# A change to a kernel

A Trainium2 kernel in raw Bass. Each change is traced through the code before it is run; then its result is given, and at the end why.

## The inputs

From the reference program:

~~~python
kernel_name = 'mk_seq_postln_d1_jaxref_r8_bbc902'
_drawn_inputs = setup_inputs
def setup_inputs(seed: int=0):
    np.random.seed(seed)
    _w = jnp.asarray
    def _L0_attn_setup():
        import jax, jax.numpy as jnp
        import numpy as np
        B, N, D = (4, 256, 128)
        H, HD = (16, 64)
        MAX_SEQ = 512
        INNER = H * HD
        def _rope_tables(n, head_dim):
            inv_freq = 1.0 / 10000.0 ** (jnp.arange(0, head_dim, 2, dtype=jnp.float32) / head_dim)
            pos = jnp.arange(n, dtype=jnp.float32)
            ang = pos[:, None] * inv_freq[None, :]
            return (jnp.sin(ang), jnp.cos(ang))
        key = jax.random.key(seed)
        ks = jax.random.split(key, 5)
        s = 0.02
        return {'x': jax.random.normal(ks[0], (B, N, D), dtype=jnp.float32), 'ln_gamma': jnp.ones((D,), jnp.float32), 'ln_beta': jnp.zeros((D,), jnp.float32), 'w_qkv': jax.random.normal(ks[1], (D, 3 * INNER), dtype=jnp.float32) * s, 'w_out': jax.random.normal(ks[2], (INNER, D), dtype=jnp.float32) * s, 'b_out': jnp.zeros((D,), jnp.float32)}
    _L0_attn_in = _L0_attn_setup()
    def _L0_ffn_setup():
        import jax, jax.numpy as jnp
        import numpy as np
        TOPK = 4
        key = jax.random.key(seed)
        ks = jax.random.split(key, 9)
        B, T, D = (4, 256, 128)
        E, H = (32, 128)
        HS = H * TOPK
        s = lambda k, shape, fan: jax.random.normal(k, shape, dtype=jnp.float32) / np.sqrt(fan)
        return {'x': jax.random.normal(ks[0], (B, T, D), dtype=jnp.float32), 'router_w': s(ks[1], (E, D), D), 'router_bias': jnp.zeros((E,), dtype=jnp.float32), 'gate_w': s(ks[2], (E, H, D), D), 'up_w': s(ks[3], (E, H, D), D), 'down_w': s(ks[4], (E, D, H), H), 'sgate_w': s(ks[5], (HS, D), D), 'sup_w': s(ks[6], (HS, D), D), 'sdown_w': s(ks[7], (D, HS), HS)}
    _L0_ffn_in = _L0_ffn_setup()
    _d = {'L0_attn_x': _L0_attn_in['x'], 'L0_attn_ln_gamma': _L0_attn_in['ln_gamma'], 'L0_attn_ln_beta': _L0_attn_in['ln_beta'], 'L0_attn_w_qkv': _L0_attn_in['w_qkv'], 'L0_attn_w_out': _L0_attn_in['w_out'], 'L0_attn_b_out': _L0_attn_in['b_out'], 'L0_ffn_router_w': _L0_ffn_in['router_w'], 'L0_ffn_router_bias': _L0_ffn_in['router_bias'], 'L0_ffn_gate_w': _L0_ffn_in['gate_w'], 'L0_ffn_up_w': _L0_ffn_in['up_w'], 'L0_ffn_down_w': _L0_ffn_in['down_w'], 'L0_ffn_sgate_w': _L0_ffn_in['sgate_w'], 'L0_ffn_sup_w': _L0_ffn_in['sup_w'], 'L0_ffn_sdown_w': _L0_ffn_in['sdown_w']}
    _x0 = _d['L0_attn_x']
    _d['L0_attn_x'] = jax.random.normal(jax.random.fold_in(jax.random.key(seed), 1), (4, 512, 128), dtype=_x0.dtype)
    del _x0
    return _d
def setup_inputs(seed=0):
    import zlib
    import numpy as np
    out = dict(_drawn_inputs(seed))
    spreads = {'L0_attn_ln_gamma': (1.0, 0.2),
     'L0_attn_ln_beta': (0.0, 0.1),
     'L0_attn_b_out': (0.0, 0.1),
     'L0_ffn_router_bias': (0.0, 0.1)}
    factors = {}
    for name, (base, spread) in spreads.items():
        noise = np.random.default_rng([zlib.crc32(name.encode()), seed]).standard_normal(out[name].shape)
        drawn = base * np.exp(spread * noise) if base else spread * noise
        out[name] = jnp.asarray(drawn.astype(out[name].dtype))
    for name, factor in factors.items():
        out[name] = (out[name] * factor).astype(out[name].dtype)
    return out
~~~

## The kernel

This version passes the check below. Parts that the changes do not touch are left out, as marked.

~~~python
from contextlib import ExitStack
import numpy as np
import concourse.bass as bass
from concourse import mybir
F32 = mybir.dt.float32
F32R = mybir.dt.float32r
ALU = mybir.AluOpType
ACT = mybir.ActivationFunctionType
AX_X = mybir.AxisListType.X
P = 128
BATCH, SEQ, D = 4, 512, 128
HEADS, HEAD_DIM = 16, 64
TILES = SEQ // P
PAIRS = HEADS // 2
HEAD_SLOTS = BATCH * HEADS
EXPERTS, HIDDEN, TOP_K = 32, 128, 4
SHARED = 4
BLOCKS = EXPERTS + SHARED
ITEMS = BLOCKS * BATCH
EPS = 1e-5
HALF = HEAD_DIM // 2
def positive(eng, sem, value):
    if not isinstance(value, int) or value > 0:
        eng.wait_ge(sem, value)
def run_slots(eng, slot, total, early, late):
    turns = total // 8
    for n in range(-early, 8):
        slot(n // 8, n % 8, lambda k, n=n: 0 <= n + k < total)
    with eng.Fori(1, turns - 1) as h:
        for r in range(8):
            slot(h, r, lambda k: True)
    for n in range(total - 8, total + late):
        slot(n // 8, n % 8, lambda k, n=n: 0 <= n + k < total)
def layer_program(nc, x, gamma, beta, wqkv, wout, bout, rope, router_w, router_b, ffn_w, out):
    with ExitStack() as ctx:
        def sb(name, shape, dt=F32):
            return ctx.enter_context(nc.sbuf_tensor(name, shape, dt))
        def sem(name):
            return ctx.enter_context(nc.semaphore(name))
        psum = ctx.enter_context(nc.psum_tensor("psum", [P, 8, 512], F32))
# ... lines 41 to 58 left out
        wqkv_raw = sb("wqkv_raw", [P, 3, P])
        wqkv_hi = sb("wqkv_hi", [P, 3, P], F32R)
        wqkv_lo = sb("wqkv_lo", [P, 3, P], F32R)
        wout_raw = sb("wout_raw", [P, 2, D])
        wout_hi = sb("wout_hi", [P, 2, D], F32R)
        wout_lo = sb("wout_lo", [P, 2, D], F32R)
        qk_flat = sb("qk_flat", [P, 2, SEQ])
        qk_swap = sb("qk_swap", [P, 2, SEQ])
        qk_hi = sb("qk_hi", [P, 2, SEQ], F32R)
        qk_lo = sb("qk_lo", [P, 2, SEQ], F32R)
        stacks = sb("stacks", [P, 2, 2, 3, SEQ], F32R)
        v_flat = sb("v_flat", [P, SEQ])
# ... lines 71 to 73 left out
        inv_sum = sb("inv_sum", [P, 4, TILES])
        probs = sb("probs", [P, 4, TILES, SEQ])
# ... lines 76 to 81 left out
        SENT = EXPERTS + 4
# ... lines 83 to 94 left out
        hidden_w = probs[:, 2, 0:2, :]
        hidden_hi = probsT_hi[:, 0:2, :]
# ... lines 97 to 112 left out
        resid_done = sem("resid_done")
        out_done = sem("out_done")
        wqkv_in = sem("wqkv_in")
        wout_in = sem("wout_in")
        wq_staged = [sem(f"wqkv_staged{m}") for m in range(3)]
        wo_staged = sem("wo_staged")
        wq_step = sem("wq_step")
        q_projected, k_projected, v_projected = sem("q_projected"), sem("k_projected"), sem("v_projected")
        q_flat_done, k_flat_done, v_flat_done = sem("q_flat_done"), sem("k_flat_done"), sem("v_flat_done")
        swapped = [sem("q_swapped"), sem("k_swapped")]
        rope_step = sem("rope_step")
        rotated = [sem("q_rotated"), sem("k_rotated")]
        stacked = [sem("q_stacked"), sem("k_stacked")]
        v_turned = sem("v_turned")
        v_hi_done, v_lo_done = sem("v_hi_done"), sem("v_lo_done")
        scored = sem("scored")
        maxed = sem("maxed")
        exped = sem("exped")
        inverted = sem("inverted")
        normalised = sem("normalised")
# ... lines 133 to 153 left out
        hidden_w_done = sem("hidden_w_done")
        hidden_hi_done, hidden_lo_done = sem("hidden_hi_done"), sem("hidden_lo_done")
        downed = sem("downed")
# ... lines 157 to 159 left out
        CONSTS = 16 * 7
        block = ctx.enter_context(nc.Block())
        def tiles_of(b):
            return slice(TILES * b, TILES * (b + 1))
        @block.sync
        def _(sp):
            for b in range(BATCH):
                sp.dma_start(x_tok[:, tiles_of(b), :], x_dram[:, b, :, :]).then_inc(x_in[b], 16)
                if b == 0:
                    sp.dma_start(wqkv_raw[:], wqkv[:, 0, :, :]).then_inc(wqkv_in, 16)
                    sp.dma_start(wout_raw[:], wout[:, 0, :, :]).then_inc(wout_in, 16)
            sp.dma_start(gamma_c[:], gamma).then_inc(consts_in, 16)
            sp.dma_start(beta_c[:], beta).then_inc(consts_in, 16)
            sp.dma_start(rope_sb[:], rope).then_inc(consts_in, 16)
            sp.dma_start(bout_row[:], bout).then_inc(consts_in, 16)
            sp.dma_start(rbias_row[:], router_b).then_inc(consts_in, 16)
            sp.dma_start(router_sb[:], router_w).then_inc(consts_in, 16)
            sp.dma_start(ffn_raw[:], ffn_w[:, 0:2, :, :]).then_inc(consts_in, 16)
            def value(v):
                if not isinstance(v, int):
                    sp.compute_val(v)
                return v
            def wait_all(*waits):
                for s, v in [(s, value(v)) for s, v in waits]:
                    positive(sp, s, v)
            def swap(m, done, w):
                wait_all((done, w + 1), (rotated[m], w))
                for piece in range(4):
                    src = HALF * piece
                    dst = HALF * (piece ^ 1)
                    sp.dma_start(qk_swap[dst:dst + HALF, m, :], qk_flat[src:src + HALF, m, :])\
                        .then_inc(swapped[m], 16)
            def stack(m, w, buf):
                wait_all((rotated[m], w + 1), (scored, 8 * w - 8))
                for s in range(2):
                    rows = slice(HEAD_DIM * s, HEAD_DIM * (s + 1))
                    top, low = slice(0, HEAD_DIM), slice(HEAD_DIM, P)
                    moves = [(stacks[top, buf, s, m, :], qk_hi), (stacks[low, buf, s, m, :], qk_lo)]
                    if m == 1:
                        moves += [(stacks[top, buf, s, 2, :], qk_lo), (stacks[low, buf, s, 2, :], qk_hi)]
                    for dst, src in moves:
                        sp.dma_start(dst.bitcast(F32), src[rows, m, :].bitcast(F32)).then_inc(stacked[m], 16)
            def slot(h, r, live):
                if r % 2 == 1 and live(3):
                    swap(0, q_flat_done, 4 * h + (r + 3) // 2)
                if r % 2 == 0 and live(2):
                    w, buf = 4 * h + (r + 2) // 2, (r + 2) // 2 % 2
                    swap(1, k_flat_done, w)
                    stack(0, w, buf)
                    stack(1, w, buf)
                if r == 0 and live(8):
                    nxt = value(h + 1)
                    for m in range(3):
                        sp.wait_ge(wq_staged[m], nxt)
                    sp.dma_start(wqkv_raw[:], wqkv[:, bass.ds(nxt, 1), :, :].rearrange("p a m n -> p (a m) n"))\
                        .then_inc(wqkv_in, 16)
                if r == 5 and live(0) and live(3):
                    nxt = value(h + 1)
                    sp.wait_ge(wo_staged, nxt)
                    sp.dma_start(wout_raw[:], wout[:, bass.ds(nxt, 1), :, :].rearrange("p a m n -> p (a m) n"))\
                        .then_inc(wout_in, 16)
            run_slots(sp, slot, HEAD_SLOTS, 3, 3)
            for par in range(2):
                sp.wait_ge(ffn_staged, par + 1)
                sp.dma_start(ffn_raw[:, par, :, :], ffn_w[:, 2 + par, :, :]).then_inc(ffn_in[par], 16)
            with sp.Fori(1, BLOCKS // 2 - 1) as h:
                for par in range(2):
                    block_no, count = value(2 * h + (2 + par)), value(2 * h + (par + 1))
                    sp.wait_ge(ffn_staged, count)
                    sp.dma_start(ffn_raw[:, par, :, :],
                                 ffn_w[:, bass.ds(block_no, 1), :, :].rearrange("p a m n -> p (a m) n"))\
                        .then_inc(ffn_in[par], 16)
            for b in range(BATCH):
                sp.wait_ge(normed, 2 * BATCH + b + 1)
                sp.dma_start(out_dram[:, b, :, :], sum_tok[:, tiles_of(b), :]).then_inc(out_done, 16)
            sp.wait_ge(out_done, 16 * BATCH)
        @block.tensor
        def _(pe):
            def three(dst, w_hi, w_lo, m_hi, m_lo, start=True, stop=True):
                nc.tensor.matmul(dst, w_lo, m_hi, start=start, stop=False)
                nc.tensor.matmul(dst, w_hi, m_lo, start=False, stop=False)
                return nc.tensor.matmul(dst, w_hi, m_hi, start=False, stop=stop)
            def turn_normed(norm):
                for b in range(BATCH):
                    pe.wait_ge(normed, BATCH * norm + b + 1)
                    for i in range(TILES):
                        mm = nc.tensor.transpose(psum[:, b, i * P:(i + 1) * P], sum_tok[:, TILES * b + i, :], ident[:])
                    mm.then_inc(norm_turned, 1)
            def turn_back(b):
                for i in range(TILES):
                    mm = nc.tensor.transpose(psum[:, 4 + b, i * P:(i + 1) * P], yT[:, b, i * P:(i + 1) * P], ident[:])
                mm.then_inc(back_turned, 1)
# ... lines 252 to 254 left out
            def slot(h, r, live):
                t = 8 * h + r
                for q in range(TILES):
                    c = 4 * t + q
                    if live(-2):
                        if q == 0:
                            pe.wait_ge(normalised, t - 1)
                        positive(pe, probsT_lo_done, c - 8 - 1)
                        for i in range(TILES):
                            mm = nc.tensor.transpose(psum[:, 2 + q % 2, i * P:(i + 1) * P],
                                                     probs[:, (r - 2) % 4, i, q * P:(q + 1) * P], ident[:])
                        mm.then_inc(probs_turned, 1)
                    if live(0):
                        if q == 0 and r % 2 == 0:
                            w = 4 * h + r // 2
                            pe.wait_ge(stacked[0], 64 * w + 64)
                            pe.wait_ge(stacked[1], 128 * w + 128)
                        positive(pe, exped, c - 1)
                        st = stacks[:, r // 2 % 2, r % 2]
# ... lines 274 to 278 left out
                    if live(-back):
                        j, rr = (q + 2) % 4, (r - back) % 8
                        pe.wait_ge(probsT_lo_done, c - 10 + 1)
                        if j == 0:
                            positive(pe, headT_lo_done, t - back - 1)
                            pair = 4 * h + (r - back) // 2
                            pe.wait_ge(v_lo_done, pair + 1)
                        lhs = v_parts[:, rr // 2, rr % 2, j, :]
                        dst = psum[:, 4 + rr % 2, :]
                        nc.tensor.matmul(dst, lhs, probsT_lo[:, j, :], start=(j == 0), stop=False)
                        nc.tensor.matmul(dst, lhs, probsT_hi[:, j, :], start=False, stop=(j == 3))\
                            .then_inc(mixed, 1)
                    if r % 2 == 1 and live(3):
                        b = (r + 3) // 2 % 4
                        w = 4 * h + (r + 3) // 2
                        if q == 1:
                            positive(pe, v_lo_done, w)
                            pe.wait_ge(wq_staged[0], h + 1 + (r + 3) // 8)
                            three(psum[:, 6, :], wqkv_hi[:, 0, :], wqkv_lo[:, 0, :], xT_hi[:, b, :],
                                  xT_lo[:, b, :]).then_inc(q_projected, 1)
                        if q == 3:
                            pe.wait_ge(q_flat_done, w + 1)
                            pe.wait_ge(wq_staged[1], h + 1 + (r + 3) // 8)
                            three(psum[:, 6, :], wqkv_hi[:, 1, :], wqkv_lo[:, 1, :], xT_hi[:, b, :],
                                  xT_lo[:, b, :]).then_inc(k_projected, 1)
                    if r % 2 == 0 and live(2):
                        b = (r + 2) // 2 % 4
                        w = 4 * h + (r + 2) // 2
                        if q == 1:
                            pe.wait_ge(k_flat_done, w + 1)
                            pe.wait_ge(wq_staged[2], h + 1 + (r + 2) // 8)
                            three(psum[:, 6, :], wqkv_hi[:, 2, :], wqkv_lo[:, 2, :], xT_hi[:, b, :],
                                  xT_lo[:, b, :]).then_inc(v_projected, 1)
                        if q == 3:
                            pe.wait_ge(v_flat_done, w + 1)
                            for i in range(TILES):
                                mm = nc.tensor.transpose(psum[:, 6, i * P:(i + 1) * P],
                                                         v_flat[:, i * P:(i + 1) * P], ident[:])
                            mm.then_inc(v_turned, 1)
                    if q == 3 and live(-3):
                        s = (r - 3) % 2
                        pe.wait_ge(headT_lo_done, t - 3 + 1)
                        pe.wait_ge(wo_staged, h + 1 + (r - 3) // 8)
                        if s == 0:
                            pe.wait_ge(y_added, BATCH + 4 * h + (r - 3) // 2)
                        three(psum[:, 7, :], wout_hi[:, s, :], wout_lo[:, s, :], headT_hi[:, s, :],
                              headT_lo[:, s, :], start=(s == 0), stop=(s == 1)).then_inc(head_projected, 1)
            run_slots(pe, slot, HEAD_SLOTS, 3, 3)
            pe.wait_ge(y_added, BATCH + HEAD_SLOTS // 2)
            for b in range(BATCH):
                turn_back(b)
            turn_normed(1)
            pe.wait_ge(summed, BATCH)
            pe.wait_ge(xT_done, 2 * BATCH)
# ... lines 333 to 340 left out
            for b in range(BATCH):
# ... lines 342 to 344 left out
                mm.then_inc(weights_turned, 1)
            def ffn_slot(h, r, live):
                k, par, b = 8 * h + r, r // 4, r % 4
                if live(0):
                    if b == 0:
                        pe.wait_ge(ffn_staged, 2 * h + par + 1)
                    positive(pe, silu_done, k)
                    three(psum[:, 4, :], ffn_hi[:, par, 0, :], ffn_lo[:, par, 0, :], xT_hi[:, b, :],
                          xT_lo[:, b, :]).then_inc(gated, 1)
                    positive(pe, hidden_done, k)
                    three(psum[:, 5, :], ffn_hi[:, par, 1, :], ffn_lo[:, par, 1, :], xT_hi[:, b, :],
                          xT_lo[:, b, :]).then_inc(upped, 1)
                    if isinstance(k, int) and k < BATCH:
                        pe.wait_ge(weightsT_done, BATCH)
                    positive(pe, hidden_w_done, k)
                    nc.tensor.matmul(psum[:, 6, :], pick_wide[:, par, :], weightsT[:, b, :],
                                     start=True, stop=True).then_inc(spread, 1)
                if live(-2):
                    r2 = (r - 2) % 8
                    par2, b2 = r2 // 4, r2 % 4
                    first = isinstance(k, int) and k - 2 < BATCH
                    last = isinstance(k, int) and k - 2 >= ITEMS - BATCH
                    pe.wait_ge(hidden_lo_done, k - 2 + 1)
                    three(psum[:, b2, :], ffn_hi[:, par2, 2, :], ffn_lo[:, par2, 2, :], hidden_hi[:, r2 % 2, :],
                          hidden_lo[:, r2 % 2, :], start=first, stop=last).then_inc(downed, 1)
            run_slots(pe, ffn_slot, ITEMS, 0, 2)
            pe.wait_ge(hidden_w_done, ITEMS)
            for b in range(BATCH):
                pe.wait_ge(ffn_y_out, b + 1)
                turn_back(b)
        @block.scalar
        def _(act):
            def norm_std(norm):
                for b in range(BATCH):
                    act.wait_ge(var_done, BATCH * norm + b + 1)
                    if norm == 0 and b == 0:
                        act.wait_ge(eps_set, 1)
                    nc.scalar.activation(std[:, tiles_of(b), :], mean_var[:, tiles_of(b), 1:2], ACT.Sqrt,
                                         bias=eps_c[:, 0:1]).then_inc(std_done, 1)
            def high_parts(norm):
                for b in range(BATCH):
                    act.wait_ge(xT_done, BATCH * norm + b + 1)
                    nc.scalar.activation(xT_hi[:, b, :], xT[:, b, :], ACT.Copy).then_inc(xT_hi_done, 1)
            norm_std(0)
            high_parts(0)
            def slot(h, r, live):
                t = 8 * h + r
                for q in range(TILES):
                    c = 4 * t + q
                    if live(-2):
                        act.wait_ge(probs_turned, c - 8 + 1)
                        positive(act, mixed, c - 8 - 3)
                        nc.scalar.activation(probsT_hi[:, q, :], psum[:, 2 + q % 2, :], ACT.Copy)\
                            .then_inc(probsT_hi_done, 1)
                    if live(0):
                        act.wait_ge(maxed, c + 1)
                        if q == 0:
                            positive(act, probs_turned, 4 * t - 12)
                        nc.scalar.activation(probs[:, r % 4, q, :], psum[:, q % 2, :], ACT.Exp,
                                             bias=neg_max[:, r % 4, q:q + 1],
                                             accum_out=row_sum[:, r % 4, q:q + 1]).then_inc(exped, 1)
                    if q == 1 and live(-3):
                        act.wait_ge(mixed, 4 * t - 8)
                        positive(act, head_projected, t - 3 - 1)
                        nc.scalar.activation(headT_hi[:, (r - 3) % 2, :], psum[:, 4 + (r - 3) % 2, :], ACT.Copy)\
                            .then_inc(headT_hi_done, 1)
                    if r % 2 == 1 and q == 2 and live(3):
                        w = 4 * h + (r + 3) // 2
                        act.wait_ge(q_projected, w + 1)
                        positive(act, rotated[0], w)
                        nc.scalar.activation(qk_flat[:, 0, :], psum[:, 6, :], ACT.Copy).then_inc(q_flat_done, 1)
                    if r % 2 == 0 and live(2):
                        w = 4 * h + (r + 2) // 2
                        if q == 0:
                            act.wait_ge(k_projected, w + 1)
                            positive(act, rotated[1], w)
                            nc.scalar.activation(qk_flat[:, 1, :], psum[:, 6, :], ACT.Copy)\
                                .then_inc(k_flat_done, 1)
                        if q == 2:
                            act.wait_ge(v_projected, w + 1)
                            positive(act, v_turned, w)
                            nc.scalar.activation(v_flat[:], psum[:, 6, :], ACT.Copy).then_inc(v_flat_done, 1)
                    if r % 2 == 1 and q == 0 and live(1):
                        w, buf = 4 * h + (r + 1) // 2, (r + 1) // 2 % 4
                        act.wait_ge(v_turned, w + 1)
                        positive(act, mixed, 8 * w - 24)
                        nc.scalar.activation(
                            v_parts[:, buf, :, :, 0:HEAD_DIM].rearrange("p s i d -> p i s d"),
                            psum[:, 6, :].rearrange("p (i s d) -> p i s d", i=TILES, s=2),
                            ACT.Copy).then_inc(v_hi_done, 1)
            run_slots(act, slot, HEAD_SLOTS, 3, 3)
            norm_std(1)
            for b in range(BATCH):
                act.wait_ge(norm_turned, BATCH + b + 1)
                nc.scalar.activation(xT[:, b, :], psum[:, b, :], ACT.Copy).then_inc(xT_done, 1)
            high_parts(1)
            act.wait_ge(r_step, 3)
            nc.scalar.activation(scores_r[:, :, 0:EXPERTS], logits[:], ACT.Exp).then_inc(r_exp, 1)
            for b in range(BATCH):
                act.wait_ge(weights_turned, b + 1)
                nc.scalar.activation(weightsT[:, b, :], psum[:, b, :], ACT.Copy).then_inc(weightsT_copied, 1)
            def ffn_slot(h, r, live):
                if live(0):
                    k = 8 * h + r
                    act.wait_ge(gated, k + 1)
                    positive(act, hidden_done, k - 1)
                    nc.scalar.activation(silu[:, r % 2, :], psum[:, 4, :], ACT.Silu).then_inc(silu_done, 1)
                    act.wait_ge(hidden_w_done, k + 1)
                    positive(act, downed, k - 1)
                    nc.scalar.activation(hidden_hi[:, r % 2, :], hidden_w[:, r % 2, :], ACT.Copy)\
                        .then_inc(hidden_hi_done, 1)
            run_slots(act, ffn_slot, ITEMS, 0, 0)
            for b in range(BATCH):
                act.wait_ge(downed, ITEMS - BATCH + b + 1)
                nc.scalar.activation(yT[:, b, :], psum[:, b, :], ACT.Copy).then_inc(ffn_y_out, 1)
            norm_std(2)
        @block.vector
        def _(dve):
            def norm_stats(norm, b):
                for n in range(TILES * b, TILES * (b + 1)):
                    ins = nc.vector.bn_stats(stats[:, n, :], (x_tok if norm == 0 else sum_tok)[:, n, :])
                ins.then_inc(stats_done, 1)
                dve.wait_ge(stats_done, BATCH * norm + b + 1)
                for n in range(TILES * b, TILES * (b + 1)):
                    ins = nc.vector.bn_aggr(mean_var[:, n, :], stats[:, n, :])
                ins.then_inc(var_done, 1)
            def norm_apply(norm, b):
                dve.wait_ge(std_done, BATCH * norm + b + 1)
                nc.vector.reciprocal(std[:, tiles_of(b), :], std[:, tiles_of(b), :]).then_inc(rstd_done, 1)
                dve.wait_ge(rstd_done, BATCH * norm + b + 1)
                for n in range(TILES * b, TILES * (b + 1)):
                    ins = nc.vector.tensor_scalar(sum_tok[:, n, :], (x_tok if norm == 0 else sum_tok)[:, n, :],
                                                  mean_var[:, n, 0:1], std[:, n, :], ALU.subtract, ALU.mult)
                ins.then_inc(normed, 1)
            def add_back(norm, b):
                dve.wait_ge(back_turned, BATCH * (norm - 1) + b + 1)
                nc.vector.tensor_tensor(sum_tok[:, tiles_of(b), :],
                                        psum[:, 4 + b, :].rearrange("p (i d) -> p i d", i=TILES),
                                        x_tok[:, tiles_of(b), :], ALU.add).then_inc(summed, 1)
                dve.wait_ge(summed, BATCH * (norm - 1) + b + 1)
            nc.vector.memset(eps_c[:], EPS).then_inc(eps_set, 1)
# ... lines 486 to 491 left out
            for b in range(BATCH):
                dve.wait_ge(norm_turned, b + 1)
                nc.vector.tensor_scalar(xT[:, b, :], psum[:, b, :], gamma_c[:, 0:1], beta_c[:, 0:1],
                                        ALU.mult, ALU.add).then_inc(xT_done, 1)
            for b in range(BATCH):
                dve.wait_ge(xT_hi_done, b + 1)
# ... lines 498 to 501 left out
            def slot(h, r, live):
                t = 8 * h + r
                for q in range(TILES):
                    c = 4 * t + q
                    if live(0):
                        dve.wait_ge(scored, c + 1)
                        if q == 0:
                            positive(dve, exped, 4 * t - 12)
                        nc.vector.tensor_reduce(neg_max[:, r % 4, q:q + 1], psum[:, q % 2, :], AX_X, ALU.max,
                                                negate=True).then_inc(maxed, 1)
                    if live(-2):
                        dve.wait_ge(probsT_hi_done, c - 8 + 1)
                        nc.vector.tensor_tensor(probsT_lo[:, q, :], psum[:, 2 + q % 2, :],
                                                probsT_hi[:, q, :].bitcast(F32), ALU.subtract)\
                            .then_inc(probsT_lo_done, 1)
                    if q == 0 and live(-1):
                        dve.wait_ge(exped, 4 * t)
                        positive(dve, normalised, t - 4)
                        nc.vector.reciprocal(inv_sum[:, (r - 1) % 4, :], row_sum[:, (r - 1) % 4, :])\
                            .then_inc(inverted, 1)
                    if q == 0 and r % 2 == 1 and live(1):
                        w, buf = 4 * h + (r + 1) // 2, (r + 1) // 2 % 4
                        dve.wait_ge(v_hi_done, w + 1)
                        for s in range(2):
                            ins = nc.vector.tensor_tensor(
                                v_parts[:, buf, s, :, HEAD_DIM:P],
                                psum[:, 6, :].rearrange("p (i s d) -> p i s d", i=TILES, s=2)[:, :, s, :],
                                v_parts[:, buf, s, :, 0:HEAD_DIM].bitcast(F32), ALU.subtract)
                        ins.then_inc(v_lo_done, 1)
                    if q == 2 and live(-3):
                        dve.wait_ge(headT_hi_done, t - 3 + 1)
                        nc.vector.tensor_tensor(headT_lo[:, (r - 3) % 2, :], psum[:, 4 + (r - 3) % 2, :],
                                                headT_hi[:, (r - 3) % 2, :].bitcast(F32), ALU.subtract)\
                            .then_inc(headT_lo_done, 1)
                    if q == 3 and r % 2 == 0 and live(-3):
                        w, b = 4 * h + (r - 3) // 2, (r - 3) // 2 % 4
                        dve.wait_ge(head_projected, 2 * w + 2)
                        dve.wait_ge(y_added, w + 1)
                        nc.vector.tensor_tensor(yT[:, b, :], psum[:, 7, :], yT[:, b, :], ALU.add)\
                            .then_inc(y_added, 1)
            run_slots(dve, slot, HEAD_SLOTS, 3, 3)
            dve.wait_ge(resid_done, 1)
            for b in range(BATCH):
                add_back(1, b)
                norm_stats(1, b)
            for b in range(BATCH):
                norm_apply(1, b)
# ... lines 549 to 553 left out
            def chain(ins):
                step[0] += 1
                ins.then_inc(r_step, 1)
                dve.wait_ge(r_step, step[0])
            def wide(v):
                return v.rearrange("p (n a) -> p n a", a=1).broadcast_to([P, 16, EXPERTS])
# ... lines 560 to 593 left out
            def ffn_slot(h, r, live):
                k = 8 * h + r
                if live(0):
                    dve.wait_ge(silu_done, k + 1)
                    dve.wait_ge(upped, k + 1)
                    nc.vector.tensor_tensor(hidden[:, r % 2, :], psum[:, 5, :], silu[:, r % 2, :], ALU.mult)\
                        .then_inc(hidden_done, 1)
                    dve.wait_ge(spread, k + 1)
                    dve.wait_ge(hidden_done, k + 1)
                    positive(dve, hidden_lo_done, k - 1)
                    nc.vector.tensor_tensor(hidden_w[:, r % 2, :], psum[:, 6, :], hidden[:, r % 2, :], ALU.mult)\
                        .then_inc(hidden_w_done, 1)
# ... lines 606 to 612 left out
        def _(pool):
            nc.gpsimd.memset(ident[:], 0.0).then_inc(ident_step, 1)
            pool.wait_ge(ident_step, 1)
            nc.gpsimd.affine_select(out=ident[:], in_=ident[:], compare_op=ALU.not_equal, fill=1.0, base=0,
                                    pattern=[[-1, P]], channel_multiplier=1).then_inc(ident_step, 1)
            picks = [0]
            def pick_chain(ins):
                picks[0] += 1
                ins.then_inc(pick_step, 1)
                pool.wait_ge(pick_step, picks[0])
            pick_chain(nc.gpsimd.memset(pick[:], 0.0))
            for first in (0, EXPERTS):
# ... lines 625 to 627 left out
            pick_chain(nc.gpsimd.affine_select(out=pick[:, EXPERTS:BLOCKS], in_=pick[:, EXPERTS:BLOCKS],
                                               compare_op=ALU.not_equal, fill=1.0, base=-2 * EXPERTS,
                                               pattern=[[0, SHARED]], channel_multiplier=1))
            nc.gpsimd.memset(scores_r[:, :, EXPERTS:SENT], -1.0).then_inc(r_sent, 1)
            pick_chain(nc.gpsimd.memset(ones_c[:], 1.0))
            rope_n, wq_n, ffn_n = [0], [0], [0]
            def split(hi, lo, raw, step, base, beside=None):
                one = ones_c[:, 0:1]
                if len(raw.shape) == 3:
                    one = one.rearrange("p (a b) -> p a b", a=1)
                nc.gpsimd.tensor_tensor(hi, raw, one.broadcast_to(list(raw.shape)), ALU.mult).then_inc(step, 1)
                if beside:
                    beside()
                pool.wait_ge(step, base + 1)
                return nc.gpsimd.tensor_tensor(lo, raw, hi.bitcast(F32), ALU.subtract)
            def stage_qkv(m, n):
                pool.wait_ge(wqkv_in, 16 * n + 16)
                used = (q_projected, k_projected, v_projected)[m]
                positive(pool, used, 4 * n)
                split(wqkv_hi[:, m, :], wqkv_lo[:, m, :], wqkv_raw[:, m, :], wq_step, 4 * n + m)\
                    .then_inc(wq_staged[m], 1)
            def stage_out(n):
                pool.wait_ge(wout_in, 16 * n + 16)
                positive(pool, head_projected, 8 * n)
                split(wout_hi[:], wout_lo[:], wout_raw[:], wq_step, 4 * n + 3).then_inc(wo_staged, 1)
            def rotate(m, w):
                done = (q_flat_done, k_flat_done)[m]
                pool.wait_ge(done, w + 1)
                pool.wait_ge(swapped[m], 64 * w + 64)
                base = 6 * w + 3 * m
                nc.gpsimd.tensor_tensor(qk_flat[:, m, :], qk_flat[:, m, :], rope_sb[:, m, 0, :], ALU.mult)
                nc.gpsimd.tensor_tensor(qk_swap[:, m, :], qk_swap[:, m, :], rope_sb[:, m, 1, :], ALU.mult)\
                    .then_inc(rope_step, 2)
                pool.wait_ge(rope_step, base + 2)
                positive(pool, stacked[m], (64 + 64 * m) * w)
                nc.gpsimd.tensor_tensor(qk_hi[:, m, :], qk_flat[:, m, :], qk_swap[:, m, :], ALU.add)
                nc.gpsimd.tensor_tensor(qk_flat[:, m, :], qk_flat[:, m, :], qk_swap[:, m, :], ALU.add)\
                    .then_inc(rope_step, 1)
                pool.wait_ge(rope_step, base + 3)
                nc.gpsimd.tensor_tensor(qk_lo[:, m, :], qk_flat[:, m, :], qk_hi[:, m, :].bitcast(F32),
                                        ALU.subtract).then_inc(rotated[m], 1)
            for m in range(3):
                stage_qkv(m, 0)
            stage_out(0)
            pool.wait_ge(consts_in, CONSTS)
            def slot(h, r, live):
                t = 8 * h + r
                if live(-1):
                    pool.wait_ge(inverted, t)
                    buf = (r - 1) % 4
                    nc.gpsimd.tensor_tensor(probs[:, buf, :, :], probs[:, buf, :, :],
                                            inv_sum[:, buf, :].rearrange("p (i a) -> p i a", a=1)
                                            .broadcast_to([P, TILES, SEQ]), ALU.mult).then_inc(normalised, 1)
                if r % 2 == 0 and live(2):
                    w = 4 * h + (r + 2) // 2
                    rotate(0, w)
                    rotate(1, w)
                if r == 4 and live(8 - 4):
                    stage_qkv(0, h + 1)
                    stage_qkv(1, h + 1)
                    stage_qkv(2, h + 1)
                if r == 3 and live(0) and (not isinstance(h, int) or h >= 1):
                    stage_out(h)
            run_slots(pool, slot, HEAD_SLOTS, 3, 3)
            pool.wait_ge(consts_in, CONSTS)
            nc.gpsimd.tensor_tensor(x_tok[:], x_tok[:], bout_row[:].rearrange("p (a d) -> p a d", a=1)
                                    .broadcast_to([P, BATCH * TILES, D]), ALU.add).then_inc(resid_done, 1)
            pool.wait_ge(probs_turned, 4 * HEAD_SLOTS)
            nc.gpsimd.memset(weights_tok[:, :, 2 * EXPERTS:P], 0.0).then_inc(pick_step, 1)
            pool.wait_ge(pick_step, picks[0] + 1)
            nc.gpsimd.memset(weights_tok[:, :, 2 * EXPERTS:2 * EXPERTS + 1], 1.0).then_inc(r_sent, 1)
            def stage_block(h, par):
                e = 2 * h + par
                if isinstance(h, int) and h == 0:
                    pool.wait_ge(consts_in, CONSTS)
                else:
                    pool.wait_ge(ffn_in[par], 16 * h)
                positive(pool, downed, 4 * e - 4)
                def widen():
                    nc.gpsimd.tensor_copy(pick_wide[:, par, :], pick[:, bass.ds(e, 1)].broadcast_to([P, P]))
                split(ffn_hi[:, par, :, :], ffn_lo[:, par, :, :], ffn_raw[:, par, :, :], ffn_step, e, widen)\
                    .then_inc(ffn_staged, 1)
            stage_block(0, 0)
            stage_block(0, 1)
            pool.wait_ge(normed, 2 * BATCH)
            pool.wait_ge(summed, BATCH)
            nc.gpsimd.tensor_copy(x_tok[:], sum_tok[:]).then_inc(resid_done, 1)
            def ffn_slot(h, r, live):
                k, par = 8 * h + r, r // 4
                if live(0):
                    pool.wait_ge(hidden_hi_done, k + 1)
                    nc.gpsimd.tensor_tensor(hidden_lo[:, r % 2, :], hidden_w[:, r % 2, :],
                                            hidden_hi[:, r % 2, :].bitcast(F32), ALU.subtract)\
                        .then_inc(hidden_lo_done, 1)
                if r % 4 == 2 and live(4) and (not isinstance(h, int) or h > 0 or par == 1):
                    if par == 0:
                        stage_block(h, 1)
                    else:
                        stage_block(h + 1, 0)
            run_slots(pool, ffn_slot, ITEMS, 0, 0)
def rope_tables():
    inv_freq = (np.float32(1.0) / np.float32(10000.0) ** (np.arange(0, HEAD_DIM, 2, dtype=np.float32) / np.float32(HEAD_DIM)))
    ang = np.arange(SEQ, dtype=np.float32)[None, :] * inv_freq.astype(np.float32)[:, None]
    cos, sin = np.cos(ang), np.sin(ang)
    cos = np.concatenate([cos] * 4, 0)
    sin = np.concatenate([-sin, sin] * 2, 0)
    k = np.stack([cos, sin], 1)
    return np.ascontiguousarray(np.stack([k * np.float32(HEAD_DIM ** -0.5), k], 1).astype(np.float32))
def kernel(**inputs):
# ... lines 737 to 763 left out
    args = [nc.dram_tensor(k, v.shape, _mybir.dt.from_np(v.dtype), kind="ExternalInput").ap()
            for k, v in arrays.items()]
    out = nc.dram_tensor("out_0", (BATCH, SEQ, D), _mybir.dt.float32, kind="ExternalOutput").ap()
# ... lines 767 to 770 left out
~~~

## The check

Each version is built for the chip and then run in the instruction-level simulator with its race detector on. The run must end, and the outputs must be finite and agree with the reference within bounds. A version can fail by a data race, a semaphore race, a deadlock, NaN or inf, wrong values, a read of memory that it has not written, or a refusal by the build. The simulator fills memory that was never written with NaN and refuses most reads of bytes that still belong to an earlier tile.

## Change 1, to the kernel above

~~~diff
--- before.py
+++ after.py
@@ -22,6 +22,8 @@
 def positive(eng, sem, value):
     if not isinstance(value, int) or value > 0:
         eng.wait_ge(sem, value)
+def at_most(value, limit):
+    return min(value, limit) if isinstance(value, int) else value
 def run_slots(eng, slot, total, early, late):
     turns = total // 8
     for n in range(-early, 8):
@@ -116,11 +118,13 @@
         wout_in = sem("wout_in")
         wq_staged = [sem(f"wqkv_staged{m}") for m in range(3)]
         wo_staged = sem("wo_staged")
-        wq_step = sem("wq_step")
+        wq_step, wo_step = sem("wq_step"), sem("wo_step")
         q_projected, k_projected, v_projected = sem("q_projected"), sem("k_projected"), sem("v_projected")
         q_flat_done, k_flat_done, v_flat_done = sem("q_flat_done"), sem("k_flat_done"), sem("v_flat_done")
         swapped = [sem("q_swapped"), sem("k_swapped")]
         rope_step = sem("rope_step")
+        turned_by = [sem("q_turned_by"), sem("k_turned_by")]
+        qk_hi_done = [sem("q_hi_done"), sem("k_hi_done")]
         rotated = [sem("q_rotated"), sem("k_rotated")]
         stacked = [sem("q_stacked"), sem("k_stacked")]
         v_turned = sem("v_turned")
@@ -200,11 +204,12 @@
                     for dst, src in moves:
                         sp.dma_start(dst.bitcast(F32), src[rows, m, :].bitcast(F32)).then_inc(stacked[m], 16)
             def slot(h, r, live):
-                if r % 2 == 1 and live(3):
-                    swap(0, q_flat_done, 4 * h + (r + 3) // 2)
+                if r % 2 == 1 and live(5):
+                    swap(0, q_flat_done, 4 * h + (r + 5) // 2)
+                if r % 2 == 0 and live(4):
+                    swap(1, k_flat_done, 4 * h + (r + 4) // 2)
                 if r % 2 == 0 and live(2):
                     w, buf = 4 * h + (r + 2) // 2, (r + 2) // 2 % 2
-                    swap(1, k_flat_done, w)
                     stack(0, w, buf)
                     stack(1, w, buf)
                 if r == 0 and live(8):
@@ -218,7 +223,7 @@
                     sp.wait_ge(wo_staged, nxt)
                     sp.dma_start(wout_raw[:], wout[:, bass.ds(nxt, 1), :, :].rearrange("p a m n -> p (a m) n"))\
                         .then_inc(wout_in, 16)
-            run_slots(sp, slot, HEAD_SLOTS, 3, 3)
+            run_slots(sp, slot, HEAD_SLOTS, 5, 3)
             for par in range(2):
                 sp.wait_ge(ffn_staged, par + 1)
                 sp.dma_start(ffn_raw[:, par, :, :], ffn_w[:, 2 + par, :, :]).then_inc(ffn_in[par], 16)
@@ -258,7 +263,7 @@
                     c = 4 * t + q
                     if live(-2):
                         if q == 0:
-                            pe.wait_ge(normalised, t - 1)
+                            pe.wait_ge(normalised, 4 * (t - 1))
                         positive(pe, probsT_lo_done, c - 8 - 1)
                         for i in range(TILES):
                             mm = nc.tensor.transpose(psum[:, 2 + q % 2, i * P:(i + 1) * P],
@@ -288,24 +293,25 @@
                         nc.tensor.matmul(dst, lhs, probsT_lo[:, j, :], start=(j == 0), stop=False)
                         nc.tensor.matmul(dst, lhs, probsT_hi[:, j, :], start=False, stop=(j == 3))\
                             .then_inc(mixed, 1)
-                    if r % 2 == 1 and live(3):
-                        b = (r + 3) // 2 % 4
-                        w = 4 * h + (r + 3) // 2
+                    if r % 2 == 1 and live(5):
+                        b = (r + 5) // 2 % 4
+                        w = 4 * h + (r + 5) // 2
                         if q == 1:
-                            positive(pe, v_lo_done, w)
-                            pe.wait_ge(wq_staged[0], h + 1 + (r + 3) // 8)
+                            positive(pe, v_lo_done, w - 1)
+                            positive(pe, k_flat_done, w)
+                            pe.wait_ge(wq_staged[0], h + 1 + (r + 5) // 8)
                             three(psum[:, 6, :], wqkv_hi[:, 0, :], wqkv_lo[:, 0, :], xT_hi[:, b, :],
                                   xT_lo[:, b, :]).then_inc(q_projected, 1)
                         if q == 3:
                             pe.wait_ge(q_flat_done, w + 1)
-                            pe.wait_ge(wq_staged[1], h + 1 + (r + 3) // 8)
+                            pe.wait_ge(wq_staged[1], h + 1 + (r + 5) // 8)
                             three(psum[:, 6, :], wqkv_hi[:, 1, :], wqkv_lo[:, 1, :], xT_hi[:, b, :],
                                   xT_lo[:, b, :]).then_inc(k_projected, 1)
                     if r % 2 == 0 and live(2):
                         b = (r + 2) // 2 % 4
                         w = 4 * h + (r + 2) // 2
                         if q == 1:
-                            pe.wait_ge(k_flat_done, w + 1)
+                            pe.wait_ge(k_flat_done, at_most(w + 2, PAIRS * BATCH))
                             pe.wait_ge(wq_staged[2], h + 1 + (r + 2) // 8)
                             three(psum[:, 6, :], wqkv_hi[:, 2, :], wqkv_lo[:, 2, :], xT_hi[:, b, :],
                                   xT_lo[:, b, :]).then_inc(v_projected, 1)
@@ -323,7 +329,7 @@
                             pe.wait_ge(y_added, BATCH + 4 * h + (r - 3) // 2)
                         three(psum[:, 7, :], wout_hi[:, s, :], wout_lo[:, s, :], headT_hi[:, s, :],
                               headT_lo[:, s, :], start=(s == 0), stop=(s == 1)).then_inc(head_projected, 1)
-            run_slots(pe, slot, HEAD_SLOTS, 3, 3)
+            run_slots(pe, slot, HEAD_SLOTS, 5, 3)
             pe.wait_ge(y_added, BATCH + HEAD_SLOTS // 2)
             for b in range(BATCH):
                 turn_back(b)
@@ -408,22 +414,28 @@
                         positive(act, head_projected, t - 3 - 1)
                         nc.scalar.activation(headT_hi[:, (r - 3) % 2, :], psum[:, 4 + (r - 3) % 2, :], ACT.Copy)\
                             .then_inc(headT_hi_done, 1)
-                    if r % 2 == 1 and q == 2 and live(3):
-                        w = 4 * h + (r + 3) // 2
+                    if r % 2 == 1 and q == 2 and live(5):
+                        w = 4 * h + (r + 5) // 2
                         act.wait_ge(q_projected, w + 1)
                         positive(act, rotated[0], w)
                         nc.scalar.activation(qk_flat[:, 0, :], psum[:, 6, :], ACT.Copy).then_inc(q_flat_done, 1)
-                    if r % 2 == 0 and live(2):
+                    if r % 2 == 0 and q == 0 and live(4):
+                        w = 4 * h + (r + 4) // 2
+                        act.wait_ge(k_projected, w + 1)
+                        positive(act, rotated[1], w)
+                        nc.scalar.activation(qk_flat[:, 1, :], psum[:, 6, :], ACT.Copy).then_inc(k_flat_done, 1)
+                    if r % 2 == 0 and q == 2 and live(2):
                         w = 4 * h + (r + 2) // 2
-                        if q == 0:
-                            act.wait_ge(k_projected, w + 1)
-                            positive(act, rotated[1], w)
-                            nc.scalar.activation(qk_flat[:, 1, :], psum[:, 6, :], ACT.Copy)\
-                                .then_inc(k_flat_done, 1)
-                        if q == 2:
-                            act.wait_ge(v_projected, w + 1)
-                            positive(act, v_turned, w)
-                            nc.scalar.activation(v_flat[:], psum[:, 6, :], ACT.Copy).then_inc(v_flat_done, 1)
+                        act.wait_ge(v_projected, w + 1)
+                        positive(act, v_turned, w)
+                        nc.scalar.activation(v_flat[:], psum[:, 6, :], ACT.Copy).then_inc(v_flat_done, 1)
+                    for m, when in ((0, r % 2 == 0 and q == 3 and live(4)), (1, r % 2 == 1 and q == 1 and live(3))):
+                        if when:
+                            w = 4 * h + (r + 4 - m) // 2
+                            act.wait_ge(turned_by[m], w + 1)
+                            positive(act, stacked[m], (64 + 64 * m) * w)
+                            nc.scalar.activation(qk_hi[:, m, :], qk_flat[:, m, :], ACT.Copy)\
+                                .then_inc(qk_hi_done[m], 1)
                     if r % 2 == 1 and q == 0 and live(1):
                         w, buf = 4 * h + (r + 1) // 2, (r + 1) // 2 % 4
                         act.wait_ge(v_turned, w + 1)
@@ -432,7 +444,7 @@
                             v_parts[:, buf, :, :, 0:HEAD_DIM].rearrange("p s i d -> p i s d"),
                             psum[:, 6, :].rearrange("p (i s d) -> p i s d", i=TILES, s=2),
                             ACT.Copy).then_inc(v_hi_done, 1)
-            run_slots(act, slot, HEAD_SLOTS, 3, 3)
+            run_slots(act, slot, HEAD_SLOTS, 5, 3)
             norm_std(1)
             for b in range(BATCH):
                 act.wait_ge(norm_turned, BATCH + b + 1)
@@ -444,16 +456,17 @@
                 act.wait_ge(weights_turned, b + 1)
                 nc.scalar.activation(weightsT[:, b, :], psum[:, b, :], ACT.Copy).then_inc(weightsT_copied, 1)
             def ffn_slot(h, r, live):
+                k = 8 * h + r
                 if live(0):
-                    k = 8 * h + r
                     act.wait_ge(gated, k + 1)
                     positive(act, hidden_done, k - 1)
                     nc.scalar.activation(silu[:, r % 2, :], psum[:, 4, :], ACT.Silu).then_inc(silu_done, 1)
-                    act.wait_ge(hidden_w_done, k + 1)
-                    positive(act, downed, k - 1)
-                    nc.scalar.activation(hidden_hi[:, r % 2, :], hidden_w[:, r % 2, :], ACT.Copy)\
+                if live(-1):
+                    act.wait_ge(hidden_w_done, k)
+                    positive(act, downed, k - 2)
+                    nc.scalar.activation(hidden_hi[:, (r - 1) % 2, :], hidden_w[:, (r - 1) % 2, :], ACT.Copy)\
                         .then_inc(hidden_hi_done, 1)
-            run_slots(act, ffn_slot, ITEMS, 0, 0)
+            run_slots(act, ffn_slot, ITEMS, 0, 1)
             for b in range(BATCH):
                 act.wait_ge(downed, ITEMS - BATCH + b + 1)
                 nc.scalar.activation(yT[:, b, :], psum[:, b, :], ACT.Copy).then_inc(ffn_y_out, 1)
@@ -516,9 +529,15 @@
                             .then_inc(probsT_lo_done, 1)
                     if q == 0 and live(-1):
                         dve.wait_ge(exped, 4 * t)
-                        positive(dve, normalised, t - 4)
+                        positive(dve, normalised, 4 * (t - 4))
                         nc.vector.reciprocal(inv_sum[:, (r - 1) % 4, :], row_sum[:, (r - 1) % 4, :])\
                             .then_inc(inverted, 1)
+                    if q in (1, 3) and live(-1):
+                        dve.wait_ge(inverted, t)
+                        for i in (q - 1, q):
+                            nc.vector.tensor_scalar(probs[:, (r - 1) % 4, i, :], probs[:, (r - 1) % 4, i, :],
+                                                    inv_sum[:, (r - 1) % 4, i:i + 1], None, ALU.mult)\
+                                .then_inc(normalised, 1)
                     if q == 0 and r % 2 == 1 and live(1):
                         w, buf = 4 * h + (r + 1) // 2, (r + 1) // 2 % 4
                         dve.wait_ge(v_hi_done, w + 1)
@@ -539,7 +558,7 @@
                         dve.wait_ge(y_added, w + 1)
                         nc.vector.tensor_tensor(yT[:, b, :], psum[:, 7, :], yT[:, b, :], ALU.add)\
                             .then_inc(y_added, 1)
-            run_slots(dve, slot, HEAD_SLOTS, 3, 3)
+            run_slots(dve, slot, HEAD_SLOTS, 5, 3)
             dve.wait_ge(resid_done, 1)
             for b in range(BATCH):
                 add_back(1, b)
@@ -644,26 +663,24 @@
                 pool.wait_ge(wqkv_in, 16 * n + 16)
                 used = (q_projected, k_projected, v_projected)[m]
                 positive(pool, used, 4 * n)
-                split(wqkv_hi[:, m, :], wqkv_lo[:, m, :], wqkv_raw[:, m, :], wq_step, 4 * n + m)\
+                split(wqkv_hi[:, m, :], wqkv_lo[:, m, :], wqkv_raw[:, m, :], wq_step, 3 * n + m)\
                     .then_inc(wq_staged[m], 1)
             def stage_out(n):
                 pool.wait_ge(wout_in, 16 * n + 16)
                 positive(pool, head_projected, 8 * n)
-                split(wout_hi[:], wout_lo[:], wout_raw[:], wq_step, 4 * n + 3).then_inc(wo_staged, 1)
+                split(wout_hi[:], wout_lo[:], wout_raw[:], wo_step, n).then_inc(wo_staged, 1)
             def rotate(m, w):
                 done = (q_flat_done, k_flat_done)[m]
                 pool.wait_ge(done, w + 1)
                 pool.wait_ge(swapped[m], 64 * w + 64)
-                base = 6 * w + 3 * m
                 nc.gpsimd.tensor_tensor(qk_flat[:, m, :], qk_flat[:, m, :], rope_sb[:, m, 0, :], ALU.mult)
                 nc.gpsimd.tensor_tensor(qk_swap[:, m, :], qk_swap[:, m, :], rope_sb[:, m, 1, :], ALU.mult)\
-                    .then_inc(rope_step, 2)
-                pool.wait_ge(rope_step, base + 2)
-                positive(pool, stacked[m], (64 + 64 * m) * w)
-                nc.gpsimd.tensor_tensor(qk_hi[:, m, :], qk_flat[:, m, :], qk_swap[:, m, :], ALU.add)
+                    .then_inc(rope_step, 1)
+                pool.wait_ge(rope_step, 2 * w + m + 1)
                 nc.gpsimd.tensor_tensor(qk_flat[:, m, :], qk_flat[:, m, :], qk_swap[:, m, :], ALU.add)\
-                    .then_inc(rope_step, 1)
-                pool.wait_ge(rope_step, base + 3)
+                    .then_inc(turned_by[m], 1)
+            def low_parts(m, w):
+                pool.wait_ge(qk_hi_done[m], w + 1)
                 nc.gpsimd.tensor_tensor(qk_lo[:, m, :], qk_flat[:, m, :], qk_hi[:, m, :].bitcast(F32),
                                         ALU.subtract).then_inc(rotated[m], 1)
             for m in range(3):
@@ -672,23 +689,20 @@
             pool.wait_ge(consts_in, CONSTS)
             def slot(h, r, live):
                 t = 8 * h + r
-                if live(-1):
-                    pool.wait_ge(inverted, t)
-                    buf = (r - 1) % 4
-                    nc.gpsimd.tensor_tensor(probs[:, buf, :, :], probs[:, buf, :, :],
-                                            inv_sum[:, buf, :].rearrange("p (i a) -> p i a", a=1)
-                                            .broadcast_to([P, TILES, SEQ]), ALU.mult).then_inc(normalised, 1)
-                if r % 2 == 0 and live(2):
-                    w = 4 * h + (r + 2) // 2
+                if r % 2 == 0 and live(4):
+                    w = 4 * h + (r + 4) // 2
                     rotate(0, w)
                     rotate(1, w)
-                if r == 4 and live(8 - 4):
+                    low_parts(0, w)
+                    low_parts(1, w)
+                if r == 2 and live(6):
                     stage_qkv(0, h + 1)
                     stage_qkv(1, h + 1)
+                if r == 5 and live(0) and live(3):
                     stage_qkv(2, h + 1)
                 if r == 3 and live(0) and (not isinstance(h, int) or h >= 1):
                     stage_out(h)
-            run_slots(pool, slot, HEAD_SLOTS, 3, 3)
+            run_slots(pool, slot, HEAD_SLOTS, 5, 3)
             pool.wait_ge(consts_in, CONSTS)
             nc.gpsimd.tensor_tensor(x_tok[:], x_tok[:], bout_row[:].rearrange("p (a d) -> p a d", a=1)
                                     .broadcast_to([P, BATCH * TILES, D]), ALU.add).then_inc(resid_done, 1)
~~~

### Trace

1. Hunks in order.
- `at_most`: clamps a Python int, leaves a register value alone.
- Semaphores: `wo_step`, `turned_by[2]`, `qk_hi_done[2]` added.
- SP: `swap(0)` moves to live(5), `swap(1)` to live(4); `stack` stays at live(2).
- PE: `normalised` counted by 4; q and k projections move to live(5); v waits for `k_flat_done` w+2. Bank 6.
- ACT: q copy at live(5), k copy at live(4), new `qk_hi` copies; the FFN `hidden_hi` copy runs one slot late.
- DVE: normalises `probs` by four `tensor_scalar` per slot.
- Pool: normalisation removed, `rotate` split from `low_parts`, staging moved to r 2 and r 5, `wq_step` base 3n+m, `wo_step` base n. All attention loops begin at -5.

2. Bank 6, first trips. n=-5: q(0), then k(0) after `q_flat_done` 1. n=-3: q(1) waits `k_flat_done` 1; k(1) follows q copy(1). n=-2: v(0) waits `k_flat_done` 2, so k(1) has left the bank; the transpose waits `v_flat_done` 1. n=-1: q(2) waits `v_lo_done` 1, which DVE gives after ACT's `v_hi_done`. In general q(w) waits `v_lo_done` w-1 and `k_flat_done` w. Each occupant is drained before the next.

3. Bank 6, the end. q(31) and k(31) run at n=57, v(30) at 58, and its ACT and DVE reads at n=59. v(31) at n=60, q 1 waits `at_most(33, 32)` = 32 on `k_flat_done`, met since n=58. There is no q(32) at n=59 to wait for `v_lo_done` 31. Can v(31) overwrite turned v(30) while it is read? At c=241 PE has first passed `positive(pe, probsT_lo_done, c - 8 - 1)` = 232. DVE gives count 232 at c=239, slot 59 q 3, after its `v_lo_done` pair of slot 59 q 0. PE has also passed `normalised` 236, another DVE update of slot 59 q 3. On ACT, `exped` 240 is the exp of c=239, later than `v_hi` of slot 59. The Trainium skill's PSUM page calls the ScalarE and VectorE queues strict FIFO, and these updates follow the reads. Ordered, by `probsT_lo_done` rather than by a named v wait.

4. The rope chain for pair w at even n, w=(n+4)/2. SP has `swap(0,w)` at n-1 and `swap(1,w)` at n. Pool `rotate(0,w)` raises `rope_step` to 2w+1, `rotate(1,w)` to 2w+2; the waits `2 * w + m + 1` match. ACT copies `qk_hi` 0 at n q 3, and `qk_hi` 1 at n+1 q 1, where (r+3)//2 gives the same w. For n=-4 and n=-3 both give 0. Pool `low_parts` waits for each copy, then raises `rotated`.

5. Who protects `qk_hi` and `qk_lo`? ACT waits `stacked[m]` at (64+64m)w before writing. Each stack issues 4 or 8 DMAs of 16, so that is every DMA of earlier pairs. `qk_lo` is written only after `qk_hi_done` w+1, so it inherits the wait. The DMA skill page says only the full increment means that data landed; the next stack needs `rotated` w+1, hence full earlier counts, so batches do not mix. `swapped` is likewise closed by `rotated[m]` w. `qk_flat` is refilled only after `rotated[m]` w, past both its ACT and Pool readers.

6. Cycle between Pool, ACT and SP? ACT at slot n q 3 needs stack(0,w-1), which SP issues at slot n after `swap(1,w)`. That swap needs ACT's k copy at slot n q 0, earlier on ACT, and `rotated[1]` w, from `low_parts(1,w-1)`, fed by ACT slot n-1 q 1. The stack's `scored` bound is 8w-16 = 4n, slots before n. ACT's q copy(w+1) at n+1 q 2 needs `rotated[0]` w+1, fed by ACT n q 3. All point backwards.

7. Weight staging. Pool r 2 stages q and k weights h+1 after `low_parts(1, 4h+3)`, fed by ACT slot 8h+3 q 1. PE at 8h+3 q 1 waits `wq_staged[0]` h+2. Does ACT's q 1 work need something behind that PE wait? Its inputs `probs_turned`, scores and `mixed` come from blocks printed before the q projection in the same q (the line defining `back` is left out; the printed j phases finish a slot at q 1). Closed. q and k for w=4h+3 finish at 8h+1, so `used` 4h+4 is reachable at r 2. v(4h+3) is at 8h+4, before r 5; its next use is at 8h+6. SP reloads raw at r 0 after all three staged counts reach h+1, the third from the previous turn's r 5. Guards: `live(6)` at r 2 and `live(3)` at r 5 both need 8h+8<64; n=-3 is excluded by `live(0)`. `wq_step` runs 3n, 3n+1, 3n+2 in staging order. `stage_out` keeps its own count n on `wo_step`.

8. Normalisation. DVE at slot t waits `exped` 4t, writes `inv_sum` for t-1, then waits `inverted` t before reading it as a pointer scalar. That wait matters: the VectorE skill page says queue order alone does not make such a read fresh. q 1 covers i=0,1 and q 3 covers i=2,3, four increments per slot. PE at t waits 4(t-1), the whole of t-2. ACT reuses `probs[r % 4]` after `probs_turned` 4t-12, later than DVE's write via PE. The reciprocal's wait 4(t-4) covers t-5. Operands are SBUF fp32 with a [P,1] scalar; shapes agree.

9. With the Pool normalise gone, Pool leaves its loop early. Its `x_tok` addition touches data whose reads precede the projections already waited through; the `weights_tok` memset still waits `probs_turned` 256. Some buffer aliases are left out, but that wait still includes DVE's last normalise through PE.

10. FFN. ACT at k does silu(k), then `hidden_hi` of k-1: waits `hidden_w_done` k and `downed` k-2, parity (r-1)%2; `late` 1 covers item 143. PE's down at k needs `hidden_lo` of k-2, from ACT slot k-1. Pool's staging at r 2 follows `hidden_hi` of item 8h+2, now at ACT slot 8h+3, needing gate 8h+3. That is the current block's last item, so it does not need the block being staged, first used at 8h+4. No cycle. DVE rewrites `hidden_w` only after `hidden_lo_done` k-1, past the late ACT read.

11. No fault stands. The riskiest access is v(31) into bank 6, closed by `positive(pe, probsT_lo_done, c - 8 - 1)` and DVE order. Residual doubt lies in left-out aliases and in the builder's handling of the new `tensor_scalar` form with `None`. The forecast is a pass.

Verdict before the run: it passes the check (chance of passing: 86 in 100).

### Result

The version passed the check.

## Why change 1 passed

A near version failed with a data race:

~~~text
PsumBankConflict: PSUM bank conflict (core 0): Activation READ(psum) and the earlier PE WRITE(psum) both use PSUM bank 6, partitions 0-31, and nothing orders them: the earlier instruction is PE instruction #23 and engine Activation is only synchronized with PE instructions through #22.
Prior Instruction I-530 :  PE Matmult wait:S[wqkv_staged0]>=1 out=[dt.float32@psum_set+3072:[[4096, 128], [1, 512]]] in=[dt.float32r@xT_hi_set+512:[[2048, 128], [1, 512]], dt.float32r@wqkv_lo_set:[[384, 128], [1, 128]]] start_tensor_calc=True stop_tensor_calc=False tile_size=(128, 128) tile_position=(0, 0) 
[cut]
~~~

From that version to this one:

~~~diff
--- before.py
+++ after.py
@@ -119,5 +119,5 @@
         wq_staged = [sem(f"wqkv_staged{m}") for m in range(3)]
         wo_staged = sem("wo_staged")
-        wq_step = sem("wq_step")
+        wq_step, wo_step = sem("wq_step"), sem("wo_step")
         q_projected, k_projected, v_projected = sem("q_projected"), sem("k_projected"), sem("v_projected")
         q_flat_done, k_flat_done, v_flat_done = sem("q_flat_done"), sem("k_flat_done"), sem("v_flat_done")
@@ -299,4 +299,5 @@
                         if q == 1:
                             positive(pe, v_lo_done, w - 1)
+                            positive(pe, k_flat_done, w)
                             pe.wait_ge(wq_staged[0], h + 1 + (r + 5) // 8)
                             three(psum[:, 6, :], wqkv_hi[:, 0, :], wqkv_lo[:, 0, :], xT_hi[:, b, :],
@@ -663,10 +664,10 @@
                 used = (q_projected, k_projected, v_projected)[m]
                 positive(pool, used, 4 * n)
-                split(wqkv_hi[:, m, :], wqkv_lo[:, m, :], wqkv_raw[:, m, :], wq_step, 4 * n + m)\
+                split(wqkv_hi[:, m, :], wqkv_lo[:, m, :], wqkv_raw[:, m, :], wq_step, 3 * n + m)\
                     .then_inc(wq_staged[m], 1)
             def stage_out(n):
                 pool.wait_ge(wout_in, 16 * n + 16)
                 positive(pool, head_projected, 8 * n)
-                split(wout_hi[:], wout_lo[:], wout_raw[:], wq_step, 4 * n + 3).then_inc(wo_staged, 1)
+                split(wout_hi[:], wout_lo[:], wout_raw[:], wo_step, n).then_inc(wo_staged, 1)
             def rotate(m, w):
                 done = (q_flat_done, k_flat_done)[m]
@@ -698,5 +699,5 @@
                     stage_qkv(0, h + 1)
                     stage_qkv(1, h + 1)
-                if r == 5 and live(3):
+                if r == 5 and live(0) and live(3):
                     stage_qkv(2, h + 1)
                 if r == 3 and live(0) and (not isinstance(h, int) or h >= 1):
~~~

Bank 6 holds the q, k and v projections in turn, so each must be read out before the next write. The tightest place is the prologue at n=-3. There q(1) reaches bank 6 right after k(0), with no v projection between them, and `positive(pe, v_lo_done, w - 1)` passes 0 and issues no wait. The only line holding q(1) back from ACT's copy of k(0) is `positive(pe, k_flat_done, w)`, which waits for 1.

The near version lacks that line. Its message names a PE Matmult waiting only on `wqkv_staged0`, writing `psum_set+3072` (6 × 512, bank 6) from `xT_hi_set+512` (b = 1) and `wqkv_lo_set`: the first matmul of q(1). The reader's line is cut, but the message says that Activation is synchronized with PE through #22 only, the instruction just before the first matmul of q(1). That instruction is the last matmul of k(0), which raises `k_projected` to 1, so the reader is ACT's k copy for pair 0. The other lines of the diff change Pool's weight staging and its step counts; none of them holds q(1) back, since it waits only for the first `wq_staged[0]`.

From n=-1 on, the line is backed up: the v projection one slot earlier waits for `at_most(w + 2, PAIRS * BATCH)`, which already includes the k copy in question. In the kernel before the change, v(w) waited for `k_flat_done` w+1 between k(w) and the next q, and q also waited for `v_lo_done` w.

The rule that two engines on one bank must be ordered comes from the message; the Trainium skill's PSUM page states it per bank and quadrant.

The trace in hindsight. Step 2 decided it: "n=-3: q(1) waits `k_flat_done` 1" is exactly the order whose absence the near run reports. Step 11 ranks v(31) as the riskiest access, whereas the near run broke at q(1); step 3's recount for v(31) still holds: 232 at c=239, 236 normalised, 32 on `k_flat_done`.

Step 7 leaned on the unprinted definition of `back`, and step 9 on unprinted aliases. The result settles both doubts of step 11 for the simulator: no alias fault showed, and the build accepted `tensor_scalar` with `None`. It settles nothing about the chip.

To carry over. When projections that share one PSUM bank move to different lead distances, list the bank's occupants through the prologue slots too: a reader once covered by an intervening occupant's wait may need its own wait where that occupant does not yet run.
